# A change to a kernel

A Trainium2 kernel in raw Bass. Each change is traced through the code before it is run; then its result is given, and at the end why.

## The inputs

From the reference program:

~~~python
kernel_name = 'mk_xattn_ffn_d1_seqx_r8_18c863'
~~~

The reference program's inputs, by name, type and shape:

~~~text
x: float32 [8, 128, 512]
ctx_4096: float32 [8, 128, 512]
mask_1x1xSxS2_bk0: bool [1, 1, 128, 128]
L0_xattn_Wq: float32 [512, 4096]
L0_xattn_Wk: float32 [512, 1024]
L0_xattn_Wv: float32 [512, 1024]
L0_xattn_Wo: float32 [4096, 512]
L0_ffn_w1: float32 [1376, 512]
L0_ffn_w2: float32 [1376, 512]
L0_ffn_w3: float32 [512, 1376]
~~~

## The kernel

This version passes the check below. Parts that the changes do not touch are left out, as marked.

~~~python
import numpy as np
import concourse.bass as bass
import concourse.mybir as mybir
B, S, D = 8, 128, 512
TOK = B * S
KT = D // 128
NKV, G, DH = 8, 4, 128
NQ = NKV * G
HID = 1376
# ... lines 10 to 16 stand in the diff
EPS = 1e-5
# ... lines 18 to 21 left out
def nf4_constants():
# ... lines 23 to 25 left out
    for i in range(15):
        d = np.float32(code[i + 1] - code[i])
        for c in (d, np.nextafter(d, np.float32(9)), np.nextafter(d, np.float32(-9))):
            if np.float32(code[i] + c) == code[i + 1]:
                steps.append(float(c))
# ... lines 31 to 37 stand in the diff
    BOUNDS, STEPS = nf4_constants()
    ctx = ExitStack()
    with ctx:
        def sem(name):
            return ctx.enter_context(nc.semaphore(name))
        def sb(name, shape, dt=f32, where=ctx):
            return where.enter_context(nc.sbuf_tensor(name, shape, dt))
        y = sb("y", [128, B, D])
# ... lines 46 to 53 stand in the diff
        bnd = sb("bnd", [128, 15])
        mv = sb("mv", [128, B, 2])
        veps = sb("veps", [128, B])
        half_neg = sb("half_neg", [128, B])
        guess = sb("guess", [128, B])
        corr = sb("corr", [128, B])
        rstd = sb("rstd", [128, B])
# ... lines 61 to 69 stand in the diff
        with ExitStack() as start:
            early = sb("early", [128, 8, 512], f32, start)
        with ExitStack() as down:
            w3h = sb("w3h", [128, HT, D], f32r, down)
        xh = sb("xh", [128, KT, TOK], f32r)
        xl = sb("xl", [128, KT, TOK], f32r)
        with ExitStack() as ffn:
            hh = sb("hh", [128, HT, TOK], f32r, ffn)
            hl = sb("hl", [128, HT, TOK], f32r, ffn)
            with ExitStack() as down:
                w3l = sb("w3l", [128, HT, D], f32r, down)
# ... lines 81 to 83 left out
            wgl = sb("wgl", [128, 2, 2, KT, 128], f32r, ffn)
        kcur = sb("kcur", [128, 2, 512])
        vcur = sb("vcur", [128, B, DH + 1])
# ... lines 87 to 92 stand in the diff
        wqh = sb("wqh", [128, G, KT, 128], f32r)
        wql = sb("wql", [128, G, KT, 128], f32r)
# ... lines 95 to 123 left out
        ks_d = nc.dram_tensor("ks_scratch", (NKV, 2, 128, 512), f32, kind="Internal").ap()
# ... lines 125 to 137 stand in the diff
        piece_hi, piece_lo, piece_lo_dve = sem("piece_hi"), sem("piece_lo"), sem("piece_lo_dve")
        k_out = [sem(f"k_out{i}") for i in range(8)]
        v_out = [sem(f"v_out{i}") for i in range(4)]
        k_in = [sem("k_in0"), sem("k_in1")]
        v_in = [sem("v_in0"), sem("v_in1")]
        nf_in, nf_max, nf_norm, nf_above = sem("nf_in"), sem("nf_max"), sem("nf_norm"), sem("nf_above")
        nf_acc, nf_scaled, nf_out = sem("nf_acc"), sem("nf_scaled"), sem("nf_out")
# ... lines 145 to 147 left out
        proj_done, cs_done, roped = sem("proj_done"), sem("cs_done"), sem("roped")
        swapped = [sem("swapped0"), sem("swapped1")]
        vproj_done, v_copied = sem("vproj_done"), sem("v_copied")
        logits_done, tanh_done, exp_done, weights_done = (sem("logits_done"), sem("tanh_done"), sem("exp_done"),
                                                          sem("weights_done"))
# ... lines 153 to 159 stand in the diff
        down_done, final_done, stored = sem("down_done"), sem("final_done"), sem("stored")
        block = ctx.enter_context(nc.Block())
        def wait(eng, what, value):
            if not isinstance(value, int) or value > 0:
                eng.wait_ge(what, value)
        NSTEP = NKV * B
        NUNIT = NKV * 2 * G
# ... lines 167 to 169 left out
        NK = 16
# ... lines 171 to 173 left out
        def nf_bufs(c):
            if c == 0:
                return nfv, nfa
            if c > NKV:
# ... lines 178 to 184 stand in the diff
            if n <= WO0:
                early_pool = len([m for m in range(n) if m in FIRST_POOL])
                wait(eng, piece_lo, early_pool)
# ... lines 188 to 205 left out
        STAGED = 20
        UNITS = [(0, 0), (1, 0), (0, 1), (1, 1)] + [(t, half) for t in range(2, HT) for half in range(2)]
# ... lines 208 to 211 left out
        def first_query(v):
# ... lines 213 to 238 stand in the diff
        def _(sp):
            def piece(n, src, slot):
# ... lines 241 to 253 left out
            def nf_load(c):
                if c == 1:
                    sp.wait_ge(nf_above, 15)
                else:
                    sp.wait_ge(nf_out, nf_stored(c - 2))
# ... lines 259 to 275 stand in the diff
                part = products(ru, slot)
                sp.dma_start(sw[0:64, slot, :], part[64:128, 1, :]).then_inc(swapped[slot], 16)
                sp.dma_start(sw[64:128, slot, :], part[0:64, 1, :]).then_inc(swapped[slot], 16)
# ... lines 279 to 292 left out
            sp.dma_start(mt8[:, :], mask_t).then_inc(mask_in, 16)
            for n in range(5, 16):
                first_piece(n)
# ... lines 296 to 309 stand in the diff
                if v == 8:
                    for i in range(8):
                        wait(sp, k_out[i], 32)
# ... lines 313 to 330 left out
            def head(kv):
                last = kv == NKV - 1
                for b in range(B):
# ... lines 334 to 338 left out
                    if b == 4 and not last:
                        wait(sp, av_done, j)
                        sp.dma_start(vcur[:, 0:4, 0:DH], vs_d[kv + 1, 0]).then_inc(v_in[0], 16)
                    query_swap(j + AHEAD)
# ... lines 343 to 365 stand in the diff
            sp.dma_start(vcur[:, 4:8, 0:DH], vs_d[0, 1]).then_inc(v_in[1], 16)
# ... lines 367 to 401 stand in the diff
                wait(sp, final_done, i + 1)
                sp.dma_start(out_d[b], y[:, b, :]).then_inc(stored, 16)
            wait(sp, stored, 16 * B)
        @block.tensor
        def _(pe):
# ... lines 407 to 413 left out
            def transpose4(out, src, p=128):
                for i in range(4):
                    last = nc.tensor.transpose(out[0:p, i * 128:(i + 1) * 128], src(i), tab[:, 2, :])
                return last
# ... lines 418 to 428 left out
            def out_unit(j):
                kv, b = j // B, j % B
                if b == 0:
# ... lines 432 to 437 stand in the diff
                    ah, al = ath[:, slot, g * 128:(g + 1) * 128], atl[:, slot, g * 128:(g + 1) * 128]
# ... lines 439 to 442 left out
            def first_transposes(i):
                pe.wait_ge(xn_done, i + 1)
                wait(pe, xt_lo, i)
                if i == 0:
# ... lines 447 to 452 stand in the diff
            for u in range(NK):
                half, kv = u // 8, u % 8
                wait(pe, cs_done, u - 1)
# ... lines 456 to 478 left out
                if u == 1:
                    pe.wait_ge(masks, 1)
                    pe.wait_ge(consts, 1)
                    nc.tensor.matmul(trp[:, 0:S], ones[:, :], maskf[:, :], start=True, stop=True)\
# ... lines 483 to 488 stand in the diff
                    pe.wait_ge(roped, NK + 8 * kv + 4 * h + 4)
                    pe.wait_ge(k_in[h], 16 * kv + 16)
                wait(pe, weights_done, j)
                nc.tensor.matmul(lgp[:, :], kcur[:, h, s * 128:(s + 1) * 128],
                                 qT[:, h, :, s * 128:(s + 1) * 128], start=True, stop=True).then_inc(logits_done, 1)
            for v in range(16):
# ... lines 495 to 497 left out
                wait(pe, v_copied, v - 1)
                bs = slice(b * 128, (b + 1) * 128)
                three(prj2[v % 2][:, :], [(cth[:, k, bs], ctl[:, k, bs], wch[c][:, k, :], wcl[c][:, k, :])
# ... lines 501 to 506 stand in the diff
                    if v == 15:
# ... lines 508 to 520 left out
            def head(kv):
                last = kv == NKV - 1
                for b in range(B):
# ... lines 524 to 529 left out
                    if j + 3 < NSTEP:
# ... lines 531 to 560 stand in the diff
                    pe.wait_ge(xt_lo, B + b - 1)
# ... lines 562 to 568 left out
            def hidden(n, w):
                t, half = UNITS[n]
                cs = slice(half * 512, (half + 1) * 512)
                if w == 0:
                    pe.wait_ge(wt_lo, 2 * t + 2)
                    if n in (0, 2):
                        pe.wait_ge(xt_lo, B + 4 * (half + 1))
                    wait(pe, h_done, n - 1)
                return three((prj, prj2)[w][n % 2][:, :],
# ... lines 578 to 584 stand in the diff
            pe.wait_ge(y_done, NSTEP - 1)
            hidden(0, 1).then_inc(gate_done, 1)
            hidden(1, 0)
            token_transposes(6)
# ... lines 589 to 609 stand in the diff
                p = 128 if n < HT - 1 else HLAST
                ah, al = hh[0:p, n, b * 128:(b + 1) * 128], hl[0:p, n, b * 128:(b + 1) * 128]
                nc.tensor.matmul(o, ah, w3h[0:p, n, :], start=n == 0, stop=False)
                nc.tensor.matmul(o, ah, w3l[0:p, n, :], start=False, stop=False)
# ... lines 614 to 620 stand in the diff
                for b in (0, 2, 4, 5, 1, 3, 6):
                    if n == 0 and b == 1:
# ... lines 623 to 635 stand in the diff
            last.then_inc(down_done, 1)
        @block.scalar
        def _(act):
# ... lines 639 to 673 left out
            def first_token_hi(i):
                act.wait_ge(xt_done, i + 1)
                nc.scalar.activation(xh[:, :, i * 128:(i + 1) * 128],
                                     trp[:, :].rearrange("p (k t) -> p k t", k=KT), ACT.Copy).then_inc(xt_hi, 1)
            def key_swap(u):
                act.wait_ge(proj_done, u + 1)
# ... lines 680 to 689 stand in the diff
                    act.dma_start(y[:, :, :], x_d.rearrange("b s d -> s b d")).then_inc(x_in, 16)
                if u == 4:
                    act.dma_start(nfv[:, :], nf_d[:, 0:CH]).then_inc(nf_in, 16)
# ... lines 693 to 697 left out
            for v in range(16):
                act.wait_ge(vproj_done, v + 1)
                wait(act, v_out[v % 4], 16 * (v // 4))
# ... lines 701 to 706 stand in the diff
                    nf_above_bound(0, i)
# ... lines 708 to 722 left out
            def head(kv):
                last = kv == NKV - 1
                for b in range(B):
# ... lines 726 to 734 left out
                    if j + 2 < 8 * NKV - 8:
# ... lines 736 to 741 stand in the diff
                        weight_hi(2)
                    if last and b in (4, 6):
                        token_hi(b - 4)
                        token_hi(b - 3)
# ... lines 746 to 756 stand in the diff
                                     xt_bank(b).rearrange("p (k t) -> p k t", k=KT), ACT.Copy).then_inc(xt_hi, 1)
# ... lines 758 to 761 left out
            def hidden_hi(n):
                t, half = UNITS[n]
                act.wait_ge(h_done, n + 1)
                nc.scalar.activation(hh[:, t, half * 512:(half + 1) * 512], hf[:, n % 2, :], ACT.Copy).then_inc(h_hi, 1)
# ... lines 766 to 776 stand in the diff
            weights(1)
# ... lines 778 to 807 left out
        @block.vector
# ... lines 809 to 829 stand in the diff
                if i == 0:
# ... lines 831 to 919 left out
            for u in range(NK):
# ... lines 921 to 932 left out
                if u in (4, 5, 6):
                    for b in range(2 * u - 8, 2 * u - 6):
# ... lines 935 to 940 stand in the diff
                    normalise(0, nrm)
# ... lines 942 to 944 left out
            def mask(j):
                dve.wait_ge(exp_done, j + 1)
                wait(dve, av_done, j - 1)
                nc.vector.tensor_tensor(eb[:, j % 2, :].rearrange("p (g t) -> p g t", g=G),
# ... lines 949 to 955 stand in the diff
                if 1 <= v < 5:
# ... lines 957 to 968 stand in the diff
                    .then_inc(y_done, 1)
# ... lines 970 to 973 left out
            def head(kv):
                last = kv == NKV - 1
                for b in range(B):
# ... lines 977 to 983 left out
                    nc.vector.tensor_tensor(atl[:, j % 4, :], trp[:, :], as_f32(ath[:, j % 4, :]),
                                            ALU.subtract).then_inc(at_lo, 1)
                    if j + 1 < NSTEP:
                        sums(j + 1)
# ... lines 988 to 995 stand in the diff
                    if u < NUNIT:
                        rope_parts(NK + u, u % 2, csq[:, :, :])
# ... lines 998 to 1020 left out
                    if last and b == 6:
                        dve.wait_ge(y_done, NSTEP - 2)
                        ln_moments(3, range(4, 6))
# ... lines 1024 to 1030 stand in the diff
            rope_parts(NK + AHEAD - 1, (AHEAD - 1) % 2, csq[:, :, :])
            mask(2)
# ... lines 1033 to 1049 left out
            def w3_low(n):
                m = 2 * HT + n
                p = 128 if n < HT - 1 else HLAST
                dve.wait_ge(wt_hi, m + 1)
                if n < 2:
# ... lines 1055 to 1063 stand in the diff
                if n == 1:
# ... lines 1065 to 1071 left out
                    w3_low(n - 2 * HT + 2)
# ... lines 1073 to 1080 stand in the diff
                w3_low(n)
                for c, i in nf_adds(NSTEP + 2 * HT + n - 2):
# ... lines 1083 to 1088 left out
        def _(pool):
# ... lines 1090 to 1107 left out
            def first_low(n):
                pool.wait_ge(piece_hi, n + 1)
                hi, lo = parts(n)
                nc.gpsimd.tensor_tensor(lo, source(n)[0], hi.bitcast(f32), ALU.subtract).then_inc(piece_lo, 1)
            def power(k, tokens):
# ... lines 1113 to 1128 stand in the diff
                    pool.wait_ge(k_out[u - 8], 16)
# ... lines 1130 to 1160 left out
            def head(kv):
# ... lines 1162 to 1168 stand in the diff
                    if j + 2 < 8 * NKV - 8:
                        weight_low(34 + j)
                    if j + AHEAD < NUNIT:
                        query_rope(j + AHEAD)
                    if last and b in (2, 4, 6):
                        power(b // 2, range(b - 2, b))
            for kv in range(NKV):
                head(kv)
            power(4, range(6, B))
            for n, (t, half) in enumerate(UNITS):
                cs = slice(half * 512, (half + 1) * 512)
# ... lines 1180 to 1186 stand in the diff
            nf_rescale(NKV + 3)
def kernel(x, ctx_4096, mask_1x1xSxS2_bk0, L0_xattn_Wq, L0_xattn_Wk, L0_xattn_Wv, L0_xattn_Wo,
# ... lines 1189 to 1194 left out
    wk = np.asarray(L0_xattn_Wk).reshape(KT, 128, NKV, 128).transpose(2, 1, 0, 3).reshape(8, 128, 512)
    wv = np.asarray(L0_xattn_Wv).reshape(KT, 128, 2, 512).transpose(2, 0, 1, 3).reshape(8, 128, 512)
# ... lines 1197 to 1217 stand in the diff
    build(nc, *args, out)
    r = run_bass_kernel_spmd(nc, [arrays], core_ids=[0])
    return r.results[0]["out"]
~~~

## The check

Each version is built for the chip and then run in the instruction-level simulator with its race detector on. The run must end, and the outputs must be finite and agree with the reference within bounds. A version can fail by a data race, a semaphore race, a deadlock, NaN or inf, wrong values, a read of memory that it has not written, or a refusal by the build. The simulator fills memory that was never written with NaN and refuses most reads of bytes that still belong to an earlier tile.

## Change 1, to the kernel above

~~~diff
--- before.py
+++ after.py
@@ -10,7 +10,6 @@
 HT = -(-HID // 128)
 HLAST = HID - 128 * (HT - 1)
 BLK = 64
-W3_RUNS = [[(0, 5), (21, 27)], [(5, 11), (27, 32)], [(11, 16), (32, 38)], [(16, 21), (38, 43)]]
 NFW = 11 * D
 CH = 22 * BLK
 MULT, CAP = 0.08838834764831845, 30.0
@@ -31,7 +30,7 @@
                 break
     assert len(steps) == 15
     return [float(b) for b in bounds], steps
-def build(nc, x_d, ctx_t, wk_d, wv_d, wq_d, wo_d, nf_d, mask_t, table_d, out_d):
+def build(nc, x_d, ctx_t, wk_d, wv_d, wq_d, wo_d, nf_d, nat_d, mask_t, table_d, out_d):
     from contextlib import ExitStack
     f32, f32r, u8 = mybir.dt.float32, mybir.dt.float32r, mybir.dt.uint8
     ALU, ACT, AX = mybir.AluOpType, mybir.ActivationFunctionType, mybir.AxisListType
@@ -46,8 +45,6 @@
         tab = sb("tab", [128, 3, 128])
         mt8 = sb("mt8", [128, S], u8)
         maskf = sb("maskf", [128, S])
-        nomask = sb("nomask", [128, S])
-        keep = sb("keep", [128, S])
         csq = sb("csq", [128, 2, S])
         ones = sb("ones", [128, 128])
         stat = sb("stat", [128, B, 6])
@@ -61,9 +58,12 @@
         nfv = sb("nfv", [128, CH])
         nfa = sb("nfa", [128, CH])
         nfp = sb("nfp", [128, 2, CH], u8)
-        nfm = sb("nfm", [128, 2, CH // BLK])
+        nat = sb("nat", [128, CH])
+        scl = sb("scl", [128, CH])
         nfg = sb("nfg", [128, CH // BLK])
-        nfr = sb("nfr", [128, CH // BLK])
+        tops = sb("tops", [128, 2, CH // BLK])
+        tops3 = sb("tops3", [128, 2, 4 * CH // BLK])
+        rows = sb("rows", [128, 2, 128])
         stage = sb("stage", [128, 4, 512])
         nrm = sb("nrm", [128, 2, D])
         rs = sb("rs", [128, 4])
@@ -87,6 +87,7 @@
         sb("vcur_end", [128, 120])
         sw = sb("sw", [128, 2, 512])
         eb = sb("eb", [128, 2, 512])
+        nomask, keep = eb[:, 0, 0:S], eb[:, 0, S:2 * S]
         qT = sb("qT", [128, 2, G, 512])
         with ExitStack() as ffn:
             nfw = sb("nfw", [128, CH], f32, ffn)
@@ -125,13 +126,14 @@
         vs_d = nc.dram_tensor("vs_scratch", (NKV, 2, 128, B // 2, DH), f32, kind="Internal").ap()
         dq12 = nc.dram_tensor("dq12_scratch", (128, 2 * NFW), f32, kind="Internal").ap()
         dq3 = nc.dram_tensor("dq3_scratch", (128, NFW), f32, kind="Internal").ap()
+        tops_d = nc.dram_tensor("tops_scratch", (8, 4 * CH // BLK // 2, 128), f32, kind="Internal").ap()
+        tops3_d = nc.dram_tensor("tops3_scratch", (2, 4, 4 * CH // 128, 128), f32, kind="Internal").ap()
         prjs = ctx.enter_context(nc.psum_tensor("prjs", [128, 2, 512], f32))
         bank = [ctx.enter_context(nc.psum_tensor(f"bank{i}", [128, 512], f32)) for i in range(3)]
         avp = ctx.enter_context(nc.psum_tensor("avp", [128, 2, 512], f32))
         trp = ctx.enter_context(nc.psum_tensor("trp", [128, 512], f32))
         prj, prj2, lgp = [prjs[:, 0, :], prjs[:, 1, :]], [bank[0], bank[1]], bank[2]
         key_pair = [prjs, avp]
-        trg = [lgp, trp]
         tab_in, mask_in, x_in = sem("tab_in"), sem("mask_in"), sem("x_in")
         piece_in = [sem(f"piece_in{i}") for i in range(4)]
         early_in = [sem(f"early_in{i}") for i in range(8)]
@@ -153,7 +155,9 @@
         av_done, recip_done, an_done = sem("av_done"), sem("recip_done"), sem("an_done")
         at_done, at_hi, at_lo = sem("at_done"), sem("at_hi"), sem("at_lo")
         out_done, y_done = sem("out_done"), sem("y_done")
-        wt_done, wt_hi, wt_lo = sem("wt_done"), sem("wt_hi"), sem("wt_lo")
+        wt_hi, wt_lo = sem("wt_hi"), sem("wt_lo")
+        nat_in, nf_turned, rows_done, rows_out, scale_in = (sem("nat_in"), sem("nf_turned"), sem("rows_done"),
+                                                            sem("rows_out"), sem("scale_in"))
         gate_done, silu_done, h_done, h_hi, h_lo = (sem("gate_done"), sem("silu_done"), sem("h_done"), sem("h_hi"),
                                                     sem("h_lo"))
         mask_step, key_swapped = sem("mask_step"), sem("key_swapped")
@@ -178,7 +182,15 @@
                 return [(nfw, nfa), (nfv, nfy), (nfa, nfv)][c - NKV - 1]
             return NF_BUF[(2 * c - 4) % 3], NF_BUF[(2 * c - 3) % 3]
         def nf_stored(c):
-            return 32 + 16 * c if c <= NKV else 32 * (c - NKV) + 32 + 16 * NKV
+            return 16 * (c + 1)
+        SCALES = [(1, 0), (0, 0), (1, 1)] + [x for c in range(2, 12) for x in ((1, c), (0, c - 1))] + [(0, 11)]
+        def scale_value(which, c):
+            upto = SCALES[:SCALES.index((which, c)) + 1]
+            return sum(32 if n < 8 else 64 for _, n in upto)
+        ADDS = [(c, i) for c in range(1, 12) for i in range(15)]
+        STREAM = [x for n, add in enumerate(ADDS)
+                  for x in ([(n // 9 + 2, None)] if n % 9 == 0 and n < 90 else []) + [add]]
+        LOOP_ITEMS = STREAM.index((9, 0))
         def products(ru, slot):
             return (cs_start if ru < NK + AHEAD else cs_loop)[:, slot, :, :]
         def split(eng, n):
@@ -213,26 +225,29 @@
             return {7: 0, 9: 1, 11: 2, 12: 3, 13: 4, 14: 5, 15: 6}.get(v)
         def nf_before(slot):
             if slot <= NSTEP:
-                return 122 * min(max(0, slot - 1), 55) // 55
+                return LOOP_ITEMS * min(max(0, slot - 1), 55) // 55
             if slot <= NSTEP + 2 * HT:
-                return 122 + 43 * min(max(slot - NSTEP - 2, 0), 20) // 20
-            return min(165 + max(0, 3 * (slot - NSTEP - 2 * HT) - 1), 16 * 11)
+                return LOOP_ITEMS + 34 * min(max(slot - NSTEP - 2, 0), 20) // 20
+            return min(LOOP_ITEMS + 34 + max(0, 3 * (slot - NSTEP - 2 * HT) - 1), len(STREAM))
+        def nf_items(slot):
+            return STREAM[nf_before(slot):nf_before(slot + 1)] if slot >= 0 else []
         def nf_adds(slot):
-            at = range(nf_before(slot), nf_before(slot + 1))
-            return [(1 + p // 16, p % 16 - p % 16 // 11) for p in at if p % 16 != 10]
-        def nf_prepares(slot):
-            return [c for c in range(2, 12) if nf_before(slot) <= 16 * c - 22 < nf_before(slot + 1)]
+            return [(c, i) for c, i in nf_items(slot) if i is not None]
+        def nf_tops(slot):
+            return [c for c, i in nf_items(slot) if i is None]
+        def nf_norms(slot):
+            return [c + 1 for c, i in nf_items(slot) if i == 9 and c < 11]
         def nf_finished(slot):
-            return [c for c in range(1, 12) if nf_before(slot) < 16 * c <= nf_before(slot + 1)]
+            return [c for c, i in nf_items(slot) if i == 14]
         def nf_signs(slot):
             return nf_adds(slot + 1)
         def nf_mask(c, i):
             n = 15 * c + i
             return nfp[:, n % 2, :] if c == 0 else (nfq if c <= NKV else nfz)[:, n % 5, :]
-        def wt_bank(n):
-            return prj[n % 2] if n < 2 else trg[n % 2]
-        def w3_bank(n):
-            return lgp if n == 1 else trp
+        def tops_bank(k, j):
+            return lgp if k < 2 else prj2[(j - 1) % 2]
+        def tops_turned(j):
+            return [min(k, 8) for k in nf_tops(j - 1) if k < 8 or k == 11]
         def xt_bank(b):
             return prj[b % 2][:, :] if b < 4 else avp[:, b % 2, :]
         @block.sync
@@ -259,17 +274,61 @@
                 sp.dma_start(nf_bufs(c)[0][:, :], nf_d[:, c * CH:(c + 1) * CH]).then_inc(nf_in, 16)
             def nf_store(c):
                 sp.wait_ge(nf_scaled, c + 1)
-                acc = nf_bufs(c)[1]
-                if 1 <= c <= NKV:
-                    at = (c - 1) % 2 * NFW + (c - 1) // 2 * CH
-                    sp.dma_start(dq12[:, at:at + CH], acc[:, :]).then_inc(nf_out, 16)
+                to = dq3[:, (c - 8) * CH:(c - 7) * CH] if c >= 8 else dq12[:, c % 2 * NFW + c // 2 * CH:
+                                                                           c % 2 * NFW + c // 2 * CH + CH]
+                sp.dma_start(to, nf_bufs(c)[1][:, :]).then_inc(nf_out, 16)
+            def nat_load(k):
+                wait(sp, nf_max, 3 * k - 2)
+                sp.dma_start(nat[:, :], nat_d[:, k * CH:(k + 1) * CH]).then_inc(nat_in, 16)
+            def rows_store(k):
+                sp.wait_ge(rows_done, k + 1)
+                if k < 8:
+                    sp.dma_start(tops_d[k], rows[0:44, 0, :]).then_inc(rows_out, 16)
                     return
-                at = 0
-                for lo, hi in W3_RUNS[max(0, c - NKV)]:
-                    sp.dma_start(dq3[:, 0:4 * HID].rearrange("p (a e) -> p a e", a=2)[:, :, lo * BLK:hi * BLK],
-                                 acc[:, :].rearrange("p (a e) -> p a e", a=2)[:, :, at * BLK:(at + hi - lo) * BLK])\
-                        .then_inc(nf_out, 16)
-                    at += hi - lo
+                for which in range(2):
+                    for part in range(4):
+                        to = tops3_d[which, part].rearrange("(n q a) r -> q a n r", q=2, a=2)
+                        for q, first in enumerate((part // 2, 21 + (part + 1) // 2)):
+                            for a in range(2):
+                                at = 44 * a + first
+                                sp.dma_start(to[q, a], rows[at:at + 21:2, which, :]).then_inc(rows_out, 16)
+            def scale_load(which, c):
+                if which == 0:
+                    sp.wait_ge(nf_norm, min(c + 2, 12) if c > 0 else 1)
+                    if c == 11:
+                        sp.wait_ge(nf_scaled, c)
+                else:
+                    wait(sp, nf_norm, c)
+                    wait(sp, nf_scaled, c - 1 if c > 1 else c)
+                if c < 8:
+                    sp.wait_ge(rows_out, 16 * (c + 1))
+                    for half in range(2):
+                        at = 22 * which + 11 * half
+                        sp.dma_start(scl[64 * half:64 * half + 64, :],
+                                     tops_d[c, at:at + 11, :].rearrange("r h -> (r h)").partition_broadcast(64))\
+                            .then_inc(scale_in, 16)
+                    return
+                sp.wait_ge(rows_out, 16 * 8 + 16 * 32)
+                for part in range(4):
+                    units = tops3_d[which, part, 11 * (c - 8):11 * (c - 7), :]
+                    sp.dma_start(scl[32 * part:32 * part + 32, :],
+                                 units.rearrange("u r -> (u r)").partition_broadcast(32)).then_inc(scale_in, 16)
+            def nf_transfers(slot):
+                for c in nf_norms(slot - 2):
+                    scale_load(0, c - 1)
+                for c in nf_finished(slot - 1):
+                    nf_store(c)
+                for c in nf_finished(slot - 2):
+                    if c + 2 < 12 and c + 2 != NKV + 1:
+                        nf_load(c + 2)
+                    if c + 2 < 12:
+                        scale_load(1, c + 2)
+                for k in nf_tops(slot - 2):
+                    if k < 8 or k == 11:
+                        rows_store(min(k, 8))
+                for k in nf_tops(slot - 1):
+                    if k < 11:
+                        nat_load(k + 1)
             def swap(ru, slot):
                 sp.wait_ge(cs_done, ru + 1)
                 wait(sp, roped, ru - 1)
@@ -296,14 +355,28 @@
             for u in range(NK):
                 if u > 0:
                     k_store(u - 1)
+                if u == 3:
+                    nat_load(0)
+                if u == 11:
+                    rows_store(0)
+                    nat_load(1)
+                if u == 12:
+                    scale_load(1, 0)
                 for n in {4: (16,), 5: (17,), 6: (18,), 7: (19,), 13: (20,), 14: (21,), 15: (22,)}.get(u, ()):
                     first_piece(n)
             k_store(NK - 1)
             for n in range(23, 28):
                 first_piece(n)
             for v in range(16):
+                if v == 7:
+                    scale_load(0, 0)
+                if v == 13:
+                    rows_store(1)
+                    nat_load(2)
                 if v == 14:
                     nf_load(1)
+                if v == 15:
+                    scale_load(1, 1)
                 if v == 5:
                     for n in range(28, 32):
                         piece(n, wo_d[n - WO0], n % 4)
@@ -343,23 +416,21 @@
                     if b in (1, 5) and not last:
                         wait(sp, logits_done, j + 3)
                         sp.dma_start(kcur[:, b // 4, :], ks_d[kv + 1, b // 4]).then_inc(k_in[b // 4], 16)
-                    for c in nf_finished(j - 1):
-                        nf_store(c)
-                    for c in nf_finished(j - 2):
-                        if c < NKV - 1:
-                            nf_load(c + 2)
+                    nf_transfers(j)
                     if j == 1:
                         nf_load(2)
+                    if j == 4:
+                        scale_load(1, 2)
                     if last and b == 1:
                         sp.wait_ge(proj_done, NK + NUNIT)
                         nf_load(NKV + 1)
-                        sp.wait_ge(nf_out, nf_stored(2))
+                        sp.wait_ge(nf_out, nf_stored(NKV - 1))
                         for n in range(4):
                             weights_in(n)
             def weights_in(n):
                 if n < 4:
                     split(sp, 8 * NKV + 24)
-                wait(sp, wt_done, n - 3)
+                wait(sp, wt_lo, n - 3)
                 col = (n % 2) * NFW + (n // 2) * D
                 sp.dma_start(stage[:, n % 4, :], dq12[:, col:col + D]).then_inc(piece_in[n % 4], 16)
             sp.dma_start(kcur[:, 1, :], ks_d[0, 1]).then_inc(k_in[1], 16)
@@ -367,35 +438,31 @@
             nf_store(0)
             for kv in range(NKV):
                 head(kv)
-            w3v = dq3[:, 0:4 * HID].rearrange("p (i h) -> p i h", i=4)
             def w3_in(n):
                 m = 2 * HT + n
-                cols = 128 if n < HT - 1 else HLAST
-                if n in (2, 5, 8):
-                    sp.wait_ge(nf_out, nf_stored(NKV + 1 + n // 3))
-                wait(sp, wt_done, m - 3)
-                sp.dma_start(stage[:, m % 4, :].rearrange("p (i h) -> p i h", i=4)[:, :, 0:cols],
-                             w3v[:, :, n * 128:n * 128 + cols]).then_inc(piece_in[m % 4], 16)
+                sp.wait_ge(nf_out, nf_stored(8 + ((n + 1) * D - 1) // CH))
+                wait(sp, wt_lo, m - 3)
+                sp.dma_start(stage[:, m % 4, :], dq3[:, n * D:(n + 1) * D]).then_inc(piece_in[m % 4], 16)
             for n in range(4, 6):
                 weights_in(n)
             for n in range(2 * HT):
                 if n % 2 == 0 and n + 6 < 2 * HT:
                     last_column = (n // 2 + 4) * D - 1
-                    sp.wait_ge(nf_out, nf_stored(2 * (last_column // CH) + 2))
+                    sp.wait_ge(nf_out, nf_stored(2 * (last_column // CH) + 1))
                     weights_in(n + 6)
                     weights_in(n + 7)
+                for c in nf_norms(NSTEP + n - 1):
+                    scale_load(0, c - 1)
                 for c in nf_finished(NSTEP + n - 1):
-                    if c < NKV + 2:
-                        nf_store(c)
+                    nf_store(c)
+                    if c < 11:
+                        scale_load(*((1, c + 2) if c < 10 else (0, 11)))
                 for c in nf_finished(NSTEP + n - 2):
-                    if c < NKV + 2:
+                    if c < 10:
                         nf_load(c + 2)
-            for n in range(4):
+            for n in range(8):
                 w3_in(n)
-            nf_store(NKV + 2)
-            for n in range(4, 8):
-                w3_in(n)
-            nf_store(NKV + 3)
+            nf_store(11)
             for n in range(8, HT):
                 w3_in(n)
             for i, b in enumerate((0, 2, 4, 5, 1, 3, 6, 7)):
@@ -432,6 +499,8 @@
                     split(pe, 8 * kv + 32)
                 pe.wait_ge(at_lo, j + 1)
                 wait(pe, y_done, j - 1)
+                for k in tops_turned(j - 1):
+                    pe.wait_ge(rows_done, k + 1)
                 o, slot = prj2[j % 2][:, :], j % 4
                 wh, wl = woh[kv % 2], wol[kv % 2]
                 for g in range(G):
@@ -447,6 +516,17 @@
                     pe.wait_ge(masks, 2)
                     pe.wait_ge(tab_in, 16)
                 transpose4(trp, lambda k: nrm[:, i % 2, k * 128:(k + 1) * 128]).then_inc(xt_done, 1)
+            def turn_tops(k, j=0):
+                pe.wait_ge(nf_max, 3 * k + 3 if k < 8 else 36)
+                wait(pe, rows_done, k)
+                wait(pe, y_done, j)
+                out = tops_bank(k, j)
+                if k < 8:
+                    last = nc.tensor.transpose(out[0:44, 0:128], tops[:, :, :].rearrange("p w b -> p (w b)"), tab[:, 2, :])
+                else:
+                    for w in range(2):
+                        last = nc.tensor.transpose(out[0:88, w * 128:w * 128 + 128], tops3[:, w, :], tab[:, 2, :])
+                last.then_inc(nf_turned, 1)
             pe.wait_ge(consts, 2)
             for i in range(2):
                 nc.tensor.matmul(lgp[:, 0:448], ones[:, :], vcur[:, 0:4, 0:112], start=True, stop=True)
@@ -483,6 +563,8 @@
                         .then_inc(mask_count, 1)
                 if u >= 11:
                     first_transposes(u - 11)
+                if u == 9:
+                    turn_tops(0)
             def logits(j):
                 kv, h, s = j // B, j % B // 4, j % 4
                 if s == 0:
@@ -501,6 +583,8 @@
                                           for k in range(KT)]).then_inc(vproj_done, 1)
                 if v < 3:
                     first_transposes(5 + v)
+                if v == 11:
+                    turn_tops(1)
                 u = first_query(v)
                 if u is not None:
                     pe.wait_ge(xt_lo, 8)
@@ -531,30 +615,17 @@
                         logits(j + 3)
                     if j + AHEAD < NUNIT:
                         q_unit(j + AHEAD)
-                    if last and b in (2, 3):
-                        weight_transposes(b - 2)
-                    if last and b == 5:
-                        weight_transposes(2)
+                    for k in tops_turned(j):
+                        turn_tops(k, j)
                     if last and b in (4, 6):
                         token_transposes(b - 4)
                         token_transposes(b - 3)
                     if j + 1 < NSTEP:
                         out_unit(j)
-            def weight_transposes(n):
-                pe.wait_ge(piece_in[n % 4], 16 * (STAGED + n // 4 + 1))
-                if n < 2:
-                    pe.wait_ge(cs_done, NK + NUNIT)
-                elif n == 2:
-                    pe.wait_ge(weights_done, NKV * B)
-                elif n == 3:
-                    pe.wait_ge(at_lo, NKV * B)
-                else:
-                    pe.wait_ge(wt_lo, n - 1)
-                transpose4(wt_bank(n), lambda k: stage[:, n % 4, k * 128:(k + 1) * 128]).then_inc(wt_done, 1)
             def token_transposes(b):
                 pe.wait_ge(xn_done, B + b + 1)
                 if b < 2:
-                    pe.wait_ge(wt_lo, b + 1)
+                    pe.wait_ge(cs_done, NK + NUNIT)
                 elif b == 4:
                     pe.wait_ge(an_done, NKV * B)
                 if b in (2, 3, 6, 7):
@@ -578,7 +649,6 @@
                              [(wgh[:, t % 2, w, k, :], wgl[:, t % 2, w, k, :], xh[:, k, cs], xl[:, k, cs])
                               for k in range(KT)])
             hidden(0, 0)
-            weight_transposes(3)
             out_unit(NSTEP - 1)
             token_transposes(4)
             token_transposes(5)
@@ -589,21 +659,7 @@
             token_transposes(7)
             pe.wait_ge(y_done, NSTEP)
             hidden(1, 1).then_inc(gate_done, 1)
-            weight_transposes(4)
-            weight_transposes(5)
-            def w3_transposes(n):
-                m = 2 * HT + n
-                p = 128 if n < HT - 1 else HLAST
-                pe.wait_ge(piece_in[m % 4], 16 * (STAGED + m // 4 + 1))
-                wait(pe, wt_lo, m if n > 2 else m - 1)
-                transpose4(w3_bank(n), lambda i: stage[:, m % 4, i * 128:i * 128 + p], p).then_inc(wt_done, 1)
             for n in range(2, len(UNITS)):
-                t, half = UNITS[n]
-                if n > 3 and half == 0 and t < HT - 1:
-                    weight_transposes(2 * t + 2)
-                    weight_transposes(2 * t + 3)
-                if n == 2 * HT - 1:
-                    w3_transposes(0)
                 hidden(n, 0)
                 hidden(n, 1).then_inc(gate_done, 1)
             def down(b, n, o):
@@ -614,7 +670,6 @@
                 return nc.tensor.matmul(o, al, w3h[0:p, n, :], start=False, stop=n == HT - 1)
             outs = [prj[0][:, :], prj[1][:, :], prj2[0][:, :], prj2[1][:, :], avp[:, 0, :], avp[:, 1, :],
                     lgp[:, :]]
-            w3_transposes(1)
             for n in range(HT):
                 pe.wait_ge(wt_lo, 2 * HT + n + 1)
                 pe.wait_ge(h_lo, units_of(n))
@@ -623,13 +678,9 @@
                         pe.wait_ge(silu_done, 2 * HT)
                     if n == 0 and b == 3:
                         pe.wait_ge(h_done, 2 * HT)
-                    if n == 0 and b == 6:
-                        pe.wait_ge(wt_lo, 2 * HT + 2)
                     last = down(b, n, outs[b])
                     if n == HT - 1:
                         last.then_inc(down_done, 1)
-                if n < HT - 2:
-                    w3_transposes(n + 2)
             pe.wait_ge(final_done, 1)
             for n in range(HT):
                 last = down(B - 1, n, outs[0])
@@ -680,10 +731,21 @@
                 pair = key_pair[u % 2]
                 nc.scalar.activation(pair[0:64, 1, :], pair[64:128, 0, :], ACT.Copy)
                 nc.scalar.activation(pair[64:128, 1, :], pair[0:64, 0, :], ACT.Copy).then_inc(key_swapped, 1)
+            def tops_rows(k, j=0):
+                act.wait_ge(nf_turned, k + 1)
+                wait(act, rows_out, 16 * k)
+                src = tops_bank(k, j)
+                if k < 8:
+                    op = nc.scalar.activation(rows[0:44, 0, :], src[0:44, 0:128], ACT.Copy)
+                else:
+                    op = nc.scalar.activation(rows[0:88, :, :].rearrange("p w d -> p (w d)"), src[0:88, 0:256], ACT.Copy)
+                op.then_inc(rows_done, 1)
             for n in range(7):
                 first_hi(n)
             for u in range(NK):
                 key_swap(u)
+                if u == 10:
+                    tops_rows(0)
                 for n in {0: (7, 8), 1: (9, 10), 2: (11, 12), 3: (13, 14), 4: (15,)}.get(u, ()):
                     first_hi(n)
                 if u == 0:
@@ -701,6 +763,8 @@
                 nc.scalar.activation(vst[:, v % 4, :], prj2[v % 2][:, :], ACT.Copy).then_inc(v_copied, 1)
                 if v < 3:
                     first_token_hi(5 + v)
+                if v == 12:
+                    tops_rows(1)
                 for n in {0: (22, 23), 1: (24,), 2: (25, 26), 3: (27,)}.get(v, ()):
                     first_hi(n)
                 for i in nf_values(v + 1):
@@ -736,6 +800,8 @@
                         high(34 + j)
                     if j + 1 < NSTEP:
                         values(j + 1)
+                    for k in tops_turned(j):
+                        tops_rows(k, j)
                     if last and b in (2, 3):
                         weight_hi(b - 2)
                     if last and b == 5:
@@ -746,11 +812,13 @@
                     for c, i in signs[1:]:
                         nf_above_bound(c, i)
             def weight_hi(n):
-                act.wait_ge(wt_done, n + 1)
+                if n == 0:
+                    act.wait_ge(roped, NK + NUNIT)
+                act.wait_ge(piece_in[n % 4], 16 * (STAGED + n // 4 + 1))
                 if n >= 4:
                     act.wait_ge(gate_done, units_of(n // 2 - 2))
                 nc.scalar.activation(wgh[:, n // 2 % 2, n % 2, :, :],
-                                     wt_bank(n)[:, :].rearrange("p (k h) -> p k h", k=KT), ACT.Copy).then_inc(wt_hi, 1)
+                                     stage[:, n % 4, :].rearrange("p (k h) -> p k h", k=KT), ACT.Copy).then_inc(wt_hi, 1)
             def token_hi(b):
                 act.wait_ge(xt_done, B + b + 1)
                 nc.scalar.activation(xh[:, :, b * 128:(b + 1) * 128],
@@ -766,11 +834,11 @@
             def down_hi(n):
                 m = 2 * HT + n
                 p = 128 if n < HT - 1 else HLAST
-                act.wait_ge(wt_done, m + 1)
+                act.wait_ge(piece_in[m % 4], 16 * (STAGED + m // 4 + 1))
                 if n < 2:
                     act.wait_ge(gate_done, 2 * HT - 1 + n)
-                nc.scalar.activation(w3h[0:p, n, :].rearrange("h (a r q) -> h a q r", a=2, q=2),
-                                     w3_bank(n)[0:p, :].rearrange("h (a q r) -> h a q r", a=2, q=2), ACT.Copy)\
+                nc.scalar.activation(w3h[0:p, n, :].rearrange("h (a r q) -> h q a r", a=2, q=2),
+                                     stage[0:p, m % 4, :].rearrange("h (q a r) -> h q a r", a=2, q=2), ACT.Copy)\
                     .then_inc(wt_hi, 1)
             weights(0)
             high(33)
@@ -809,21 +877,22 @@
         def _(dve):
             def as_f32(ap):
                 return ap.bitcast(f32)
-            def blocks(ap):
-                return ap.rearrange("p (b e) -> p b e", e=BLK)
-            def spread(ap):
-                return ap.rearrange("p (b o) -> p b o", o=1).to_broadcast([128, CH // BLK, BLK])
-            def nf_prepare(c):
-                dve.wait_ge(nf_in, 16 * c + 16)
-                wait(dve, nf_scaled, c - 1)
-                wait(dve, nf_norm, c)
-                top = nfm[:, c % 2, :]
-                nc.vector.tensor_reduce(top, blocks(nf_bufs(c)[0][:, :]), axis=AX.X, op=ALU.max,
-                                        apply_absolute_value=True).then_inc(nf_max, 1)
-                dve.wait_ge(nf_max, 3 * c + 1)
+            def nf_top(k):
+                dve.wait_ge(nat_in, 16 * k + 16)
+                if k < 8:
+                    wait(dve, nf_turned, k)
+                    top, inverse = tops[:, 0, :], tops[:, 1, :]
+                    out = top.rearrange("p (half j) -> p j half", half=2)
+                    src = nat[:, :].rearrange("p (j half e) -> p j half e", half=2, e=BLK)
+                else:
+                    at = slice(22 * (k - 8), 22 * (k - 7))
+                    top, inverse = tops3[:, 0, at], tops3[:, 1, at]
+                    out, src = top, nat[:, :].rearrange("p (b e) -> p b e", e=BLK)
+                nc.vector.tensor_reduce(out, src, axis=AX.X, op=ALU.max, apply_absolute_value=True).then_inc(nf_max, 1)
+                dve.wait_ge(nf_max, 3 * k + 1)
                 nc.vector.scalar_tensor_tensor(nfg[:, :], top, 0.0, top, ALU.is_equal, ALU.add).then_inc(nf_max, 1)
-                dve.wait_ge(nf_max, 3 * c + 2)
-                nc.vector.reciprocal(nfr[:, :], nfg[:, :]).then_inc(nf_max, 1)
+                dve.wait_ge(nf_max, 3 * k + 2)
+                nc.vector.reciprocal(inverse, nfg[:, :]).then_inc(nf_max, 1)
             def nf_add(c, i):
                 n, acc = 15 * c + i, nf_bufs(c)[1]
                 dve.wait_ge(nf_above, n + 1)
@@ -935,6 +1004,8 @@
                         nc.vector.bn_stats(stat[:, b, :], y[:, b, :])
                 if u == 7:
                     ln_moments(0, range(B), 6)
+                if u == 8:
+                    nf_top(0)
                 if u == 9:
                     ln_rstd(0, range(B))
                 if u == 10:
@@ -949,7 +1020,6 @@
                                         lgp[:, :].rearrange("p (g t) -> p g t", g=G),
                                         maskf[:, :].rearrange("p (o t) -> p o t", o=1).to_broadcast([128, G, S]),
                                         ALU.mult).then_inc(weights_done, 1)
-            nf_prepare(0)
             for v in range(16):
                 if v < 3:
                     token(5 + v)
@@ -957,12 +1027,13 @@
                     first_low(19 + 2 * v)
                 for i in nf_values(v):
                     nf_add(0, i)
+                if v == 10:
+                    nf_top(1)
                 if v == 15:
                     mask(0)
                 u = first_query(v)
                 if u is not None:
                     rope_parts(NK + u, u % 2, csq[:, :, :])
-            nf_prepare(1)
             def add_out(unit):
                 dve.wait_ge(out_done, unit + 1)
                 nc.vector.tensor_tensor(y[:, unit % 8, :], prj2[unit % 2][:, :], y[:, unit % 8, :], ALU.add)\
@@ -988,8 +1059,8 @@
                     between = max(1, len(adds) - 1)
                     for c, i in adds[1 - last:between]:
                         nf_add(c, i)
-                    for c in nf_prepares(j):
-                        nf_prepare(c)
+                    for k in nf_tops(j):
+                        nf_top(k)
                     if j + 3 < NSTEP:
                         mask(j + 3)
                     u = j + AHEAD
@@ -1024,7 +1095,7 @@
             def weight_lo(n):
                 dve.wait_ge(wt_hi, n + 1)
                 nc.vector.tensor_tensor(wgl[:, n // 2 % 2, n % 2, :, :],
-                                        wt_bank(n)[:, :].rearrange("p (k h) -> p k h", k=KT),
+                                        stage[:, n % 4, :].rearrange("p (k h) -> p k h", k=KT),
                                         as_f32(wgh[:, n // 2 % 2, n % 2, :, :]), ALU.subtract).then_inc(wt_lo, 1)
             mask(1)
             sums(0)
@@ -1055,9 +1126,9 @@
                     dve.wait_ge(h_done, 2 * HT - 1 + n)
                 if n == 2:
                     dve.wait_ge(h_lo, 2 * HT)
-                nc.vector.tensor_tensor(w3l[0:p, n, :].rearrange("h (a r q) -> h a q r", a=2, q=2),
-                                        w3_bank(n)[0:p, :].rearrange("h (a q r) -> h a q r", a=2, q=2),
-                                        as_f32(w3h[0:p, n, :]).rearrange("h (a r q) -> h a q r", a=2, q=2),
+                nc.vector.tensor_tensor(w3l[0:p, n, :].rearrange("h (a r q) -> h q a r", a=2, q=2),
+                                        stage[0:p, m % 4, :].rearrange("h (q a r) -> h q a r", a=2, q=2),
+                                        as_f32(w3h[0:p, n, :]).rearrange("h (a r q) -> h q a r", a=2, q=2),
                                         ALU.subtract).then_inc(wt_lo, 1)
             for n in range(len(UNITS)):
                 t, half = UNITS[n]
@@ -1073,8 +1144,6 @@
                 if n == 2:
                     weight_lo(4)
                     weight_lo(5)
-                for c in nf_prepares(NSTEP + n):
-                    nf_prepare(c)
                 for c, i in nf_adds(NSTEP + n):
                     nf_add(c, i)
             for n in range(2, HT):
@@ -1113,16 +1182,16 @@
                 pool.wait_ge(ln_var, k + 1)
                 bs = slice(tokens[0], tokens[-1] + 1)
                 nc.gpsimd.tensor_tensor(guess[:, bs], veps[:, bs], half_neg[:, bs], ALU.pow).then_inc(ln_guess, 1)
-            def nf_blocks(buf, by):
-                blocks = buf[:, :].rearrange("p (b e) -> p b e", e=BLK)
-                return nc.gpsimd.tensor_tensor(blocks, blocks, by.rearrange("p (b o) -> p b o", o=1)
-                                               .to_broadcast([128, CH // BLK, BLK]), ALU.mult)
+            def nf_scale(buf):
+                return nc.gpsimd.tensor_tensor(buf[:, :], buf[:, :], scl[:, :], ALU.mult)
             def nf_normalise(c):
-                pool.wait_ge(nf_max, 3 * c + 3)
-                nf_blocks(nf_bufs(c)[0], nfr[:, :]).then_inc(nf_norm, 1)
+                pool.wait_ge(nf_in, 16 * c + 16)
+                pool.wait_ge(scale_in, scale_value(1, c))
+                nf_scale(nf_bufs(c)[0]).then_inc(nf_norm, 1)
             def nf_rescale(c):
                 pool.wait_ge(nf_acc, 15 * c + 15)
-                nf_blocks(nf_bufs(c)[1], nfm[:, c % 2, :]).then_inc(nf_scaled, 1)
+                pool.wait_ge(scale_in, scale_value(0, c))
+                nf_scale(nf_bufs(c)[1]).then_inc(nf_scaled, 1)
             first_low(6)
             for u in range(NK):
                 if u >= 8:
@@ -1162,7 +1231,7 @@
                 last = kv == NKV - 1
                 for b in range(B):
                     j = 8 * kv + b
-                    for c in nf_prepares(j - 1):
+                    for c in nf_norms(j - 1):
                         nf_normalise(c)
                     for c in nf_finished(j - 1):
                         nf_rescale(c)
@@ -1180,7 +1249,7 @@
                 pool.wait_ge(h_hi, n + 1)
                 nc.gpsimd.tensor_tensor(hl[:, t, cs], hf[:, n % 2, :], hh[:, t, cs].bitcast(f32), ALU.subtract)\
                     .then_inc(h_lo, 1)
-                for c in nf_prepares(NSTEP + n):
+                for c in nf_norms(NSTEP + n):
                     nf_normalise(c)
                 for c in nf_finished(NSTEP + n):
                     nf_rescale(c)
@@ -1197,21 +1266,22 @@
     wq = np.asarray(L0_xattn_Wq).reshape(KT, 128, NQ, 128).transpose(2, 1, 0, 3).reshape(NQ, 128, 512)
     wo = np.asarray(L0_xattn_Wo).reshape(NQ, 128, D)
     w1, w2, w3 = (np.asarray(w) for w in (L0_ffn_w1, L0_ffn_w2, L0_ffn_w3))
-    parts = [np.pad(w, ((0, HT * 128 - HID), (0, 0))).reshape(HT, 128, D).transpose(1, 0, 2).reshape(128, NFW)
-             for w in (w1, w2)]
+    w12 = [np.pad(w, ((0, HT * 128 - HID), (0, 0))).reshape(HT, 128, KT, 128) for w in (w1, w2)]
+    by_unit = [w.transpose(3, 0, 2, 1).reshape(128, NFW) for w in w12]
+    by_hid = [w.transpose(1, 0, 2, 3).reshape(128, NFW) for w in w12]
+    third = np.pad(w3, ((0, 0), (0, HT * 128 - HID))).reshape(2, 128, 2, HT, 128).transpose(4, 3, 2, 0, 1)
     by_row = np.pad(w3.reshape(2, 128, 43, BLK).transpose(1, 0, 2, 3), ((0, 0), (0, 0), (0, 1), (0, 0)))
-    cols = [[b for lo, hi in runs for b in range(lo, hi)] for runs in W3_RUNS]
-    third = [by_row[:, :, (c + [43])[:11]].reshape(128, CH) for c in cols]
-    quarters = [w[:, q * CH:(q + 1) * CH] for q in range(4) for w in parts]
-    nf = np.concatenate([third[0]] + quarters + third[1:], axis=1)
+    def in_turn(ws, last):
+        return np.concatenate([w[:, q * CH:(q + 1) * CH] for q in range(4) for w in ws] + [last.reshape(128, NFW)], axis=1)
+    nf, nat = in_turn(by_unit, third), in_turn(by_hid, by_row)
     mask = f(np.asarray(mask_1x1xSxS2_bk0)[0, 0].T)
     inv = (np.float32(1.0) / np.float32(10000.0) ** (np.arange(0, DH, 2, dtype=np.float32) / np.float32(DH))).astype(np.float32)
     phase = np.tile(np.arange(S, dtype=np.float32)[None, :] * inv[:, None], (2, 1)).astype(np.float32)
     sign = np.where(np.arange(DH) < DH // 2, 1.0, -1.0)[:, None]
     table = np.stack([np.cos(phase), sign * np.sin(phase), np.eye(128)], axis=1).astype(np.float32)
-    nc = bacc.Bacc("TRN2", target_bir_lowering=False, num_devices=1)
+    nc = bacc.Bacc("TRN2", target_bir_lowering=False, num_devices=1, dynamic_dma_scratch_size=4096)
     arrays = {"x_in": f(x), "ctx_pieces": f(ct), "wk_pieces": f(wk), "wv_pieces": f(wv), "wq_pieces": f(wq),
-              "wo_pieces": f(wo), "nf_chunks": f(nf), "mask_t": mask, "tables": table}
+              "wo_pieces": f(wo), "nf_chunks": f(nf), "nf_natural": f(nat), "mask_t": mask, "tables": table}
     args = [nc.dram_tensor(name, a.shape, mybir.dt.from_np(a.dtype), kind="ExternalInput").ap()
             for name, a in arrays.items()]
     out = nc.dram_tensor("out", (B, S, D), mybir.dt.float32, kind="ExternalOutput").ap()
~~~

### Trace

1. Hunks, in the order of the diff.
 - `W3_RUNS` goes and `nat_d` is added. `nomask` and `keep` become slices of `eb`; `nfm` and `nfr` go; `nat`, `scl`, `tops`, `tops3` and `rows` come.
 - DRAM scratch `tops_d` and `tops3_d` are added; `trg` and `wt_done` go; semaphores `nat_in, nf_turned, rows_done, rows_out, scale_in` come.
 - `SCALES`, `STREAM` and `LOOP_ITEMS` are new; `nf_stored`, `nf_before` and the slot lists change.
 - SP gets `nat_load`, `rows_store`, `scale_load`, `nf_transfers`, and new store, load and w3 orders.
 - PE drops the weight transposes and gains `turn_tops`. ACT gains `tops_rows`, and the weight highs read `stage`.
 - DVE has `nf_top` in place of `nf_prepare`. Pool multiplies by `scl`, with waits on `nf_in` and `scale_in`.
 - The host layouts change, and `dynamic_dma_scratch_size=4096` is set.

2. Space. CH = 22*64 = 1408, so `nat` and `scl` take 5632 bytes each, `tops` 176, `tops3` 704, `rows` 1024: 13168 in all. Removed: 512 + 512 + 176 + 88 = 1288. The growth is 11880 bytes. The Trainium skill's SBUF page puts the DMA-descriptor scratch at 16 KiB per partition. Cutting it to 4096 frees 12288, which covers the growth by 408 bytes.

3. Scale buffer order. `scl` is a single buffer, so are its loads issued in `SCALES` order: (1,0), (0,0), (1,1), (1,2), (0,1), (1,3), (0,2), ...? SP issues (1,0) at u=12, (0,0) at v=7, (1,1) at v=15 and (1,2) at j=4. After that, `nf_norms(slot-2)` gives `(0, c-1)` and `nf_finished(slot-2)` gives `(1, c+2)`, which alternate as listed. Reuse is guarded: (0,c) waits `nf_norm` c+2, and (1,c) waits `nf_norm` c and `nf_scaled` c-1. Order and buffer reuse close.

4. The start. `nat_load(1)` at u=11 waits `nf_max` 1, the reduce that read `nat`. DVE `nf_top(1)` at v=10 waits `nat_in` 32, PE turns at v=11 on `nf_max` 6, ACT copies at v=12 on `nf_turned` 2, SP stores at v=13 on `rows_done` 2, and (1,1) waits `rows_out` 32. The chain has no cycle.

5. The table rows for w3. `rows_store(8)` makes 2*4*2*2 = 32 stores, 512 increments, matching `16 * 8 + 16 * 32`. The last row start is 44 + 23 = 67, and rows 67 to 87 step 2 are 11 rows, inside 88. `to[q, a]` is 11 by 128. Shapes close.

6. Slots of the stream. ADDS has 165 items, and ten tops are put in at n = 0, 9, ..., 81. (9,0) is add 120, so `LOOP_ITEMS` = 120 + 10 = 130. For slots up to 64, `nf_before(s)` = 130*min(s-1, 55)//55.
 - First trip: `nf_before(2)` = 2, so slot 1 holds top 2 and (1,0). (1,9) has index 11; `nf_before(6)` = 11, so it is in slot 6, and Pool normalises chunk 2 at j=7. That needs (1,2), sent at j=4, and `nf_load(2)`, sent at j=1. SP sends (0,1) at j=8 after `nf_norm` 3. This closes.
 - Chunk 1 ends at index 16, slot 8. Pool rescales at j=9 with (0,1), and SP loads chunk 3 at j=10. (2,9), index 27, is in slot 12, so normalise(3) is at Pool j=13. This closes.
 - Middle: top 11 has index 90, slot 39, so its rows are stored at SP slot 41. (6,14) has index 99, slot 43, so (1,8) comes at slot 45, after those rows. This closes.

7. PSUM for the tops in the loop. `tops_bank(k, j)` is `prj2[(j-1)%2]`. PE waits `y_done` j, so `add_out(j-1)` has read the bank, and `out_unit(j+1)` waits `rows_done` k+1 through `tops_turned(j)`. The bank is free on both sides.

8. The last chunks in the loop. Does chunk 9 arrive in time now that the stream reaches the end of chunk 8 inside the loop? (8,9) is add 114, index 124. `nf_before(53)` = 6760//55 = 122 and `nf_before(54)` = 6890//55 = 125. So it lies in slot 53 and `nf_norms(53)` = [9].
 Pool runs `for c in nf_norms(j - 1): nf_normalise(c)`, so at j=54 it meets `pool.wait_ge(nf_in, 16 * c + 16)`, which is 160.

9. Loads counted on `nf_in`. ACT loads chunk 0, and SP loads 1 at v=14 and 2 at j=1. `nf_transfers` loads c+2 for finished chunks 1 to 6, which are chunks 3 to 8. Finished chunk 7 gives c+2 = 9, excluded by `c + 2 != NKV + 1`. That is nine loads, or 144.
 The tenth can come only from `if last and b == 1: ... nf_load(NKV + 1)`, at SP j = 57, or from finished chunk 8. (8,14) has index 129; `nf_before(55)` = 127 and `nf_before(56)` = 130, so it is in slot 55 and its load falls in `nf_transfers(57)`. Either way nothing raises `nf_in` past 144 before SP reaches j=57.

10. Can SP reach j=57? At j=55, `nf_transfers(55)` takes `nf_norms(53)` = [9] and calls `scale_load(0, 8)`. Its first line is `sp.wait_ge(nf_norm, min(c + 2, 12) if c > 0 else 1)`, hence `nf_norm` 10. Normalises of chunks 0 to 8 give 9; the tenth is `nf_normalise(9)`, the instruction held on Pool by `nf_in` 160.
 SP therefore waits for Pool, and Pool waits for a load that SP issues two trips later. SP's instruction stream is in order, and no other engine issues an `nf_in` load after chunk 0. The cycle does not depend on timing.

11. Comparison with the removed code: its loop quota was 122 items, and chunk 9's prepare stood at 16*9 - 22 = 122, the first item after the loop. Its normalise came after the j=57 load, so the exclusion of chunk 9 did no harm there. The new 130-item quota moved that normalise to j=54 while the load stayed at j=57.

12. A second fault lies behind it. At j=57 `nf_transfers(57)` would issue `nf_load(10)` ahead of `nf_load(9)`, so `nf_in` 160 could be met by the wrong chunk. It is not reached, since SP stops at j=55.

13. Other places, briefly. `weight_hi` and `down_hi` now wait on `piece_in` directly, and `weights_in` waits `wt_lo`, the last reader of `stage`. The host's `by_unit` is already turned, matching the removed transposes. The first accesses to `eb` through `nomask` and `keep` are in lines left out and are not judged.

14. Weighing. The cycle of steps 8 to 10 holds on every schedule: SP at j=55 on `nf_norm` 10, Pool at j=54 on `nf_in` 160. The misordered load of step 12 comes later. The forecast is a hang late in the attention loop.

Verdict before the run: it deadlocks (chance of passing: 3 in 100).

### Result

The version deadlocked.

~~~text
DeadlockException: Deadlock detected!
simulate(): machine quiescent with 11 timeline(s) still parked — deadlock:
  Core 0: PL waits for SP, SP waits for PL.
  Core 0: PL is stuck at I-9183 (EventSemaphore, just before kernel.py:1186): nf_in (Sem134) is 144 and must be >= 160. SP I-828 (DMACopy, kernel.py:274) would add 16, but comes 7 instructions after I-818, where SP is stuck; 2 more instructions would add to it.
  Core 0: SP is stuck at I-818 (EventSemaphore, just before kernel.py:314): nf_norm (Sem136) is 9 and must be >= 10. PL I-9184 (TensorTensor, kernel.py:1186) would add 1, but comes 1 instruction after I-9183, where PL is stuck; 2 more instructions would add to it.
  Core 0: ACT is stuck at I-6542 (Activation, kernel.py:777): logits_done (Sem158) is 60 and must be >= 61. PE I-4095 (Matmult, kernel.py:574) would add 1, but comes 1 instruction after I-4094, where PE is stuck; 3 more instructions would add to it.
  Core 0: PE is stuck at I-4094 (EventSemaphore, just before kernel.py:574): ro
~~~

## Trying a fix

Steps 8 to 10 found this: Pool holds at `nf_in` 144 against 160, and SP at `nf_norm` 9 against 10. The trigger, `LOOP_ITEMS` from `(9, 0)`, must move `(8, 9)` and chunk 8's finish past the loop, curing step 12 too. Chunk 9's load must keep its `proj_done` guard.

~~~diff
--- before.py
+++ after.py
@@ -191,5 +191,5 @@
         STREAM = [x for n, add in enumerate(ADDS)
                   for x in ([(n // 9 + 2, None)] if n % 9 == 0 and n < 90 else []) + [add]]
-        LOOP_ITEMS = STREAM.index((9, 0))
+        LOOP_ITEMS = STREAM.index((8, 9))
         def products(ru, slot):
             return (cs_start if ru < NK + AHEAD else cs_loop)[:, slot, :, :]
@@ -228,6 +228,6 @@
                 return LOOP_ITEMS * min(max(0, slot - 1), 55) // 55
             if slot <= NSTEP + 2 * HT:
-                return LOOP_ITEMS + 34 * min(max(slot - NSTEP - 2, 0), 20) // 20
-            return min(LOOP_ITEMS + 34 + max(0, 3 * (slot - NSTEP - 2 * HT) - 1), len(STREAM))
+                return LOOP_ITEMS + 40 * min(max(slot - NSTEP - 2, 0), 20) // 20
+            return min(LOOP_ITEMS + 40 + max(0, 3 * (slot - NSTEP - 2 * HT) - 1), len(STREAM))
         def nf_items(slot):
             return STREAM[nf_before(slot):nf_before(slot + 1)] if slot >= 0 else []
~~~

The quota becomes 124, so `(8, 9)` falls in slot 66 and `(8, 14)` in slot 68; SP passes j=57 and loads chunk 9 before chunk 10. Using 40 keeps the unit phase ending at 164, so `(10, 14)`, index 159, finishes in slot 83 and SP still stores chunk 10. Scale order stays as in `SCALES`. Space is untouched. Unseen overlays, the `eb` masks and the late w3 path, the last never reached before, remain the risk; a pass is somewhat more likely than not. Chance of passing: 60 in 100.

The patched version passed the check.

The run confirms that the patch cures the fault: the deadlock is gone and the check passes, though the patched version was not run on a chip. It gives up part of the longer loop quota, 124 items in place of 130, and so any overlap of chunk 9's normalise with the attention loop. The new quota and the two 40s were tested only together. The order of chunks 9 and 10 still rests on the quota, since `c + 2 != NKV + 1` names only chunk 9.

## Why change 1 failed

The rule is in the code: each wait stood ahead of every remaining increment that could meet the other, so no schedule frees either engine. `scl` is one buffer, so the load for (0,8) had to follow the reading of (1,9).

Before change 1 the load of chunk 9 was just as late, but chunk 9's prepare was first met in slot 66. The smaller quota was the protection.

A chip would hang too (not run); the Trainium skill's hang page lists unsatisfiable waits as a cause.

The trace in hindsight. The trace's forecast of a hang late in the loop was right, and steps 8 to 10 decided it. Step 3 is false as a general statement: "(0,c) waits `nf_norm` c+2, and (1,c) waits `nf_norm` c and `nf_scaled` c-1". The code gives 1 for (0,0), 12 for (0,11), and `nf_scaled` 1 for (1,1). This does not touch the finding.

Step 12's second fault is real in the printed order but was never reached. In the patched version chunk 8 finishes in slot 68, so SP issues `nf_load(10)` after the head loop, behind chunk 9. Step 13 left `eb` open on left-out lines; the patched version keeps `nomask` and `keep` in `eb` and passes, so the check found no fault there.

To carry over. When a quota of spread work is raised, recompute the slot of each item whose load or buffer another engine's queue serves, above all near the old end, and compare it with the trip at which another engine's queue issues that item's load and refills a shared single buffer.
